# A change to a kernel

A Trainium2 kernel in raw Bass. Each change is traced through the code before it is run; then its result is given, and at the end why.

## The inputs

From the reference program:

~~~python
kernel_name = 'mk_prb_d4_jaxref_r8_d48a6e'
~~~

The reference program's inputs, by name, type and shape:

~~~text
L0_attn_x: float32 [4, 512, 128]
L0_attn_Wq: float32 [128, 128]
L0_attn_Wk: float32 [128, 128]
L0_attn_Wv: float32 [128, 128]
L0_attn_Wo: float32 [128, 128]
L0_attn_W_down_kv: float32 [128, 32]
L0_attn_W_up_k: float32 [32, 128]
L0_attn_W_up_v: float32 [32, 128]
L0_ffn_U1: float32 [128, 32]
L0_ffn_V1: float32 [32, 512]
L0_ffn_b1: float32 [512]
L0_ffn_U2: float32 [512, 32]
L0_ffn_V2: float32 [32, 128]
L0_ffn_b2: float32 [128]
L1_attn_u: float32 [128]
L1_attn_W: float32 [384, 128]
L1_attn_b: float32 [384]
L1_attn_gamma: float32 [128]
L1_attn_beta: float32 [128]
L1_ffn_w_gate: float32 [352, 128]
L1_ffn_w_up: float32 [352, 128]
L1_ffn_w_down: float32 [128, 352]
L2_attn_basis_q: float32 [32, 128]
L2_attn_phase_q: float32 [128, 32]
L2_attn_amp_q: float32 [128, 32]
L2_attn_basis_k: float32 [32, 128]
L2_attn_phase_k: float32 [128, 32]
L2_attn_amp_k: float32 [128, 32]
L2_attn_basis_v: float32 [32, 128]
L2_attn_phase_v: float32 [128, 32]
L2_attn_amp_v: float32 [128, 32]
L2_attn_basis_o: float32 [32, 128]
L2_attn_phase_o: float32 [128, 32]
L2_attn_amp_o: float32 [128, 32]
L2_ffn_router_w: float32 [128, 32]
L2_ffn_w_gate: float32 [32, 128, 96]
L2_ffn_w_up: float32 [32, 128, 96]
L2_ffn_w_down: float32 [32, 96, 128]
L2_ffn_sh_gate: float32 [128, 256]
L2_ffn_sh_up: float32 [128, 256]
L2_ffn_sh_down: float32 [256, 128]
L2_ffn_sh_gate_w: float32 [128, 1]
L3_attn_wq: float32 [128, 128]
L3_attn_bq: float32 [128]
L3_attn_wk: float32 [128, 128]
L3_attn_bk: float32 [128]
L3_attn_wv: float32 [128, 128]
L3_attn_bv: float32 [128]
L3_attn_wo: float32 [128, 128]
L3_attn_bo: float32 [128]
L3_attn_rot_cos: float32 [512, 4]
L3_attn_rot_sin: float32 [512, 4]
L3_ffn_Wg: float32 [128, 16]
L3_ffn_W1: float32 [16, 128, 256]
L3_ffn_b1: float32 [16, 256]
L3_ffn_W11: float32 [16, 128, 256]
L3_ffn_b11: float32 [16, 256]
L3_ffn_W2: float32 [16, 256, 128]
L3_ffn_b2: float32 [16, 128]
L3_ffn_Ws1: float32 [128, 512]
L3_ffn_bs1: float32 [512]
L3_ffn_Ws11: float32 [128, 512]
L3_ffn_bs11: float32 [512]
L3_ffn_Ws2: float32 [512, 128]
L3_ffn_bs2: float32 [128]
~~~

## The kernel

This version passes the check below. Parts that the changes do not touch are left out, as marked.

~~~python
import numpy as np
from contextlib import ExitStack
import concourse.bass as bass
from concourse import mybir
F32 = mybir.dt.float32
BF16 = mybir.dt.bfloat16
I32 = mybir.dt.int32
ALU = mybir.AluOpType
ACT = mybir.ActivationFunctionType
AX = mybir.AxisListType
NB, S, D = 4, 512, 128
NT = NB * S // 128
H, DH = 16, 8
C0 = 10000.0
MAGIC = 12582912.0
NEG = -3.0e38
class Signal:
    def __init__(self, sem, by):
        self.sem, self.by = sem, by
        self.value, self.after = 0, {}
    def up(self, *event):
        self.value += self.by
        self.after[event] = self.value
        return self.sem, self.by
    def mark(self, *event):
        self.after[event] = self.value
class Engine:
    def __init__(self, e, dry=False):
        self.e, self.dry, self.passed = e, dry, {}
    def wait_ge(self, signal, *event):
        value = signal.after.get(event, 0) if self.dry else signal.after[event]
        if value > self.passed.get(signal, 0):
            self.passed[signal] = value
            self.e.wait_ge(signal.sem, value)
    def wait_last(self, signal):
        if signal.value > self.passed.get(signal, 0):
            self.passed[signal] = signal.value
            self.e.wait_ge(signal.sem, signal.value)
class Count:
    def __getattr__(self, name):
        return lambda *a, **k: self
def program(nc, T, out):
    with ExitStack() as ctx:
        build(nc, ctx, T, out)
def build(nc, ctx, T, out):
    def sb(name, shape, dt=F32):
        return ctx.enter_context(nc.sbuf_tensor(name, shape, dt))
    signals = []
    def signal(name, by=1):
        signals.append(Signal(ctx.enter_context(nc.semaphore(name)), by))
        return signals[-1]
    def loads(name):
        return signal("d_" + name, 16)
    X = sb("X", [128, NT, D])
    XN = sb("XN", [128, NT, D])
    XT = sb("XT", [128, NB * S])
    YT = XN[:, :, :].rearrange("p n d -> p (n d)")
    RA = sb("RA", [128, 22528])
    RB = sb("RB", [128, 13824])
    PR = [RA[:, 12288 + 2048 * i:12288 + 2048 * i + 2048].rearrange("p (a k) -> p a k", a=4) for i in range(5)]
# ... lines 61 to 65 left out
    QK = sb("QK", [128, 2, 512])
# ... lines 67 to 72 left out
    R = sb("R", [128, 512])
# ... lines 74 to 87 left out
    wT = sb("wT", [128, 512])
# ... lines 89 to 91 left out
    PS = ctx.enter_context(nc.psum_tensor("PS", [128, 8, 512], F32))
    bank = [PS[:, i, :] for i in range(8)]
# ... lines 94 to 102 left out
    Y = RB[:, 2048:4096].rearrange("p (u j k) -> p u j k", u=2, j=2)
    Hb = RA[:, 8192:12288].rearrange("p (u c k) -> p u c k", u=2, c=4)
    low = RB[0:32, 12288:13824].rearrange("p (u k) -> p u k", u=3)
    def bs(b):
        return slice(512 * b, 512 * b + 512)
    def dram(name, shape, dt=F32):
        return nc.dram_tensor(name, shape, dt, kind="Internal").ap()
# ... lines 110 to 135 left out
    XM = RA[:, 16640:18688].rearrange("p (n d) -> p n d", n=16)
# ... lines 137 to 139 left out
    SC = RA[:, 16400:16432].rearrange("p (u k) -> p u k", u=2)
# ... lines 141 to 143 left out
    FY = RA[:, 20480:22528]
    rw = wsm[:, 0:33]
    bas = W5
    ph, am = W4[:, 0, :], W4[:, 1, :]
    nn, rr = W4[:, 2, :], W4[:, 3, :]
    wT2 = wT[0:96, 0:128]
    woT2 = wT[0:32, 128:256]
    baT2 = wT[:, 256:384]
    w2gu = RB[:, 0:6144].rearrange("p (e i) -> p e i", e=32)
    s2gu = RB[:, 6144:6656]
# ... lines 154 to 156 left out
    IDX = RA[:, 8192:8256].bitcast(I32).rearrange("p (n j) -> p n j", j=4)
    WJ = RA[:, 8256:8320].rearrange("p (n j) -> p n j", j=4)
    TE = RA[0:1, 8320:8416].bitcast(I32)
    SG = RA[:, 8416:8432]
    XG = RA[:, 8448:9216].rearrange("p (u t k) -> p u t k", u=3, t=2)
    HB = RA[:, 9472:9984].rearrange("p (u k) -> p u k", u=2)
    HT = RA[:, 9984:10496].rearrange("p (u c k) -> p u c k", u=2, c=2)
    XGTs = (RB[:, 11008:11520].rearrange("p (u k) -> p u k", u=2), RA[:, 9216:9472].rearrange("p (u k) -> p u k", u=2))
    YOs = (RB[:, 11520:12288].rearrange("p (u k) -> p u k", u=3), RA[:, 10496:10880].rearrange("p (u k) -> p u k", u=3))
    BI = RA[0:54, 10880:11136].bitcast(BF16)
    SELB = RA[0:54, 11136:12288].bitcast(BF16)
    LG = RA[:, 12288:14336]
    VS = RA[:, 14848:15360]
    EQ = RA[:, 15360:15872]
    MB = RA[:, 15872:16128].bitcast(BF16)
    MC = RA[:, 16128:16416].bitcast(BF16)
    CN = RA[:, 16416:16544].rearrange("p (u e) -> p u e", u=4)
    CM = RA[0:1, 16640:19712]
# ... lines 175 to 186 left out
    w3d = RB[:, 9216:13824].rearrange("p (c k) -> p c k", k=128)
    wT3 = wT[:, 256:512].rearrange("p (c k) -> p c k", c=2)
    wr3 = wT[:, 0:256].rearrange("p (c k) -> p c k", c=2)
    rtm = RA[:, 22272:22528]
    ones = R[0:1, :]
# ... lines 192 to 194 left out
    X_IN, CONST, W0, DECAY, ONES, ZERO = loads("x"), loads("const"), loads("w0"), loads("decay"), loads("ones"), loads("zero")
    W1, W1F, W2A, W2, W3A, W3 = loads("w1"), loads("w1f"), loads("w2a"), loads("w2"), loads("w3a"), loads("w3")
    B3, SEL, B2IN, B2UP, B2DN, B3UP, B3DN = (loads(n) for n in ("b3", "sel", "b2in", "b2up", "b2dn", "b3up", "b3dn"))
    SPLIT_OUT = [loads(f"split{i}") for i in range(2)]
    STACK = [loads(f"stack{i}") for i in range(4)]
    MAXROW = [loads(f"maxrow{i}") for i in range(2)]
    SCAT = loads("scatter")
    XGIN = [loads(f"xg{i}") for i in range(3)]
    YOUT = [loads(f"yout{i}") for i in range(3)]
    GATH = [loads(f"gather{i}") for i in range(6)]
    STORE = loads("store")
    XT_P, SCORE, TURN, VALUE, MISC = (signal("pe_" + n) for n in ("xt", "score", "turn", "value", "misc"))
    FF_P, GATE_P, HID, XTURN, HTURN, DOWN = (signal("pe_" + n) for n in ("ff", "gate", "hid", "xturn", "hturn", "down"))
    LN, XT_V, CLIP, ROWMAX, MISC_V, PARTS_V, FIN, XW = (signal("dve_" + n) for n in ("ln", "xt", "clip", "rowmax", "misc", "parts", "fin", "x"))
    FF_V, GATE_V, SCAN, CARRY, ROUTE, GATED, YO_V, COMB = (signal("dve_" + n) for n in ("ff", "gate", "scan", "carry", "route", "gated", "yo", "comb"))
    SQ, XT_A, EXP, EVAC, MISC_A, FF_A, GATE_A, TANH, ROUTE_A = (signal("act_" + n) for n in ("sqrt", "xt", "exp", "evac", "misc", "ff", "gate", "tanh", "route"))
    STEP_H, XG_A, HT_A = signal("act_step"), signal("act_xg"), signal("act_ht")
    SET, PARTS_P, BIAS_P = signal("pool_set"), signal("pool_parts"), signal("pool_bias")
    def beside(layer):
        lag = 2 if layer == 0 else 6
        todo = {}
        for g in range(16):
            n = 4 * g + 4 + lag
            todo.setdefault(n, []).insert(0, ("out4", g))
            todo.setdefault(n + 1, []).insert(0, ("divide", g))
            if g % 4 == 3:
                last = ("otok", "proj", "add") if layer != 2 else ("otok", "proj", "proj2", "add")
                for i, name in enumerate(last):
                    todo.setdefault(n + 2 + i, []).append((name, g // 4))
        if layer:
            for g in range(16):
                todo.setdefault(4 * g + 3, []).append(("max", g))
                todo.setdefault(4 * g + 4, []).append(("maxrow", g))
        for b in range(1, 4):
            for i in range(prep_steps[layer]):
                n = 16 * (b - 1) + 1 + i
                if layer and i == prep_steps[layer] - 1:
                    n = 16 * (b - 1) + 1 + lag
                todo.setdefault(n, []).append(("prep", b, i))
        return todo
    prep_steps = {0: 5, 2: 4, 3: 4}
    side = {layer: beside(layer) for layer in (0, 2, 3)}
    shared = ([(n, s2gu, 256, [s2d[:, c, :] for c in range(2)], None) for n in range(16)],
              [(n, w3gu[:, 16 + s_, :], 256, [w3d[:, 32 + 2 * s_ + c, :] for c in range(2)], 16 + s_) for n in range(16) for s_ in range(2)])
    topk, ntiles, nexps, ffs, dn0s, groups, slows = (4, 2), (NT2, NT3), (32, 16), (96, 256), (6656, 9216), (2, 1), (2, 0)
    items = [len(shared[lx]) + ntiles[lx] // groups[lx] for lx in range(2)]
    def expert_steps(lx):
        nsh, G, ni = len(shared[lx]), groups[lx], items[lx]
        steps = [[("scatter",), ("hidden", 0)], [("gated", 0)]]
        for i in range(ni):
            r = G * (i - nsh + 4)
            steps.append(([("rows", r)] if r >= 0 and r % 2 == 0 and r < ntiles[lx] else []) + [("hturned", i)])
            steps += [[] for _ in range(slows[lx] if i < nsh - 4 else 0)]
            steps.append([("hidden", i + 1)] if i + 1 < ni else [])
            steps.append(([("gated", i + 1)] if i + 1 < ni else []) + ([("turned", i + 2)] if nsh <= i + 2 < ni else []))
            steps.append([("down", i)])
        steps += [[] for _ in range(10)]
        pairs = 16 * topk[lx]
        for i in range(pairs + 6):
            steps.append(([("combine", i - 6)] if i >= 6 else []) + ([("weights",)] if i == pairs and lx == 0 else [])
                         + ([("gather", i)] if i < pairs else []))
            steps.append([])
        return steps
    def spread(steps, rate):
        slots, credit, at = {}, 0.0, 0
        for n in range(72):
            for i in range(4):
                credit += rate
                while credit >= 1.0:
                    credit -= 1.0
                    slots.setdefault((n, i), []).extend(steps[at] if at < len(steps) else [])
                    at += 1
        return slots, [t for s in steps[at:] for t in s]
    plan = {2: spread(expert_steps(0), 1.9), 3: spread(expert_steps(1), 1.65)}
    ff_steps = [[("w", i, s)] for i in range(6) for s in range(10)]
    ff_steps += [[("wt", i)] for i in range(3)]
    for n in range(16):
        if n % 2 == 0:
            ff_steps += [[("x", n, s)] for s in range(10)] + [[("xt", n)]]
        ff_steps += [[("mm", n)]] + [[("h", n, s)] for s in range(12)] + [[("ht", n)]]
        if n % 4 == 3:
            ff_steps += [[("dn", n // 4)]]
    wave_steps = [[("wave", s)] for s in range(11)]
    between = {t: s for t, s in enumerate(wave_steps + ff_steps)}
    def pe_program(pe):
        e = pe.e
        free = [[] for _ in range(8)]
        def claim(bk):
            for what, *event in free[bk]:
                pe.wait_ge(what, *event)
        def turned(bk, sources):
            for j, s in enumerate(sources):
                ins = e.transpose(bank[bk][0:s.shape[-1], j * 128:j * 128 + s.shape[0]], s, ident[0:s.shape[0], 0:s.shape[0]])
            return ins
        def mm(o, l, r, first=True, last=True):
            return e.matmul(o, l, r, start=first, stop=last)
        def to_features(layer):
            pe.wait_ge(CONST, "all")
            for i in range(4):
                claim(4 + i)
                pe.wait_ge(LN, "out", layer, 4 * i + 3)
                turned(4 + i, [XN[:, 4 * i + j, :] for j in range(4)]).then_inc(*XT_P.up(layer, i))
                free[4 + i] = [(XT_A if i % 2 else XT_V, layer, i)]
        def wait_xt(layer, b):
            pe.wait_ge(XT_A if b % 2 else XT_V, layer, b)
        def prep0(b, i):
            claim(7)
            if i == 0:
                wait_xt(0, b)
                pe.wait_ge(CONST, "all")
                mm(bank[7], W4[:, 0, :], XT[:, bs(b)]).then_inc(*MISC.up("q", 0, b))
                free[7] = [(MISC_A, "q", 0, b)]
            elif i == 1:
                pe.wait_ge(MISC_V, "wkv")
# ... lines 309 to 322 left out
        def prep2(b, i):
            claim(7)
            if i == 0:
                wait_xt(2, b)
                pe.wait_ge(MISC_A, "baT")
                mm(bank[7][0:96, :], baT2[:, 0:96], XT[:, bs(b)]).then_inc(*MISC.up("res", b))
                free[7] = [(MISC_A, "res", b)]
            elif i == 1:
                mm(bank[7], wT2[0:32, :], resT[0:32, :]).then_inc(*MISC.up("q", 2, b))
                free[7] = [(MISC_A, "q", 2, b)]
            elif i == 2:
                mm(bank[7], wT2[32:64, :], resT[32:64, :]).then_inc(*MISC.up("k", 2, b))
                free[7] = [(MISC_A, "k", 2, b)]
            else:
                for j in range(4):
                    ins = mm(bank[7][:, 128 * j:128 * j + 128], resT[64:96, 128 * j:128 * j + 128], wT2[64:96, :])
                ins.then_inc(*MISC.up("v", 2, b))
                free[7] = [(MISC_V, "v", 2, b)]
# ... lines 341 to 356 left out
        def back_to_x(layer, b):
            claim(7)
            pe.wait_ge(FIN, layer, b) if layer < 2 else pe.wait_ge(MISC_A, "fin", layer, b)
            turned(7, [fin[:, 128 * j:128 * j + 128] for j in range(4)]).then_inc(*MISC.up("x", layer, b))
            free[7] = [(XW, "x", layer, b)]
        def aside(layer, task):
# ... lines 363 to 365 left out
            elif name == "divide":
                claim(7)
                pe.wait_ge(MISC_A, "out4", layer, g)
                turned(7, [OT4[:, 128 * j:128 * j + 128] for j in range(4)]).then_inc(*MISC.up("out", layer, g))
                free[7] = [(MISC_V, "out", layer, g)]
            elif name == "otok":
                claim(7)
                turned(7, [Otok[:, j, :] for j in range(4)]).then_inc(*MISC.up("otok", layer, g))
                free[7] = [(MISC_A, "otf", layer, g)]
            elif name == "proj":
# ... lines 376 to 379 left out
                elif layer == 2:
                    ins = mm(bank[7][0:32, :], baT2[:, 96:128], OTf[:, :])
                    free[7] = [(MISC_V, "lat", g)]
                else:
# ... lines 384 to 386 left out
            elif name == "proj2":
                claim(7)
                mm(bank[7], woT2[:, :], lat).then_inc(*MISC.up("proj2", g))
                free[7] = [(MISC_A, "fin", 2, g)]
            elif name == "add":
# ... lines 392 to 415 left out
        def attention0():
            for n in range(64 + 8):
                s, h, k = (n // 4) % 4, n % 4, n - 2
                for u in range(2):
# ... lines 420 to 426 left out
                    if 0 <= k < 64:
                        for kt in (2 * u, 2 * u + 1):
                            bk = 4 + kt % 2
                            claim(bk)
                            pe.wait_ge(EXP, 0, k, 3)
                            turned(bk, [PR[k % 3][:, qt, 128 * kt:128 * kt + 128] for qt in range(4)]).then_inc(*TURN.up(k, kt))
                            free[bk] = [(EVAC, 0, k, kt)]
                    for kt in (2 * u, 2 * u + 1):
# ... lines 435 to 437 left out
        def routing(lx, layer):
            ne, w, ncol = nexps[lx], (rw, wg3)[lx], (33, 16)[lx]
            for b in range(4):
                wait_xt(layer, b)
            pe.wait_ge((W2A, W3A)[lx], "all")
            for n in range(16):
                if n % 8 == 0:
# ... lines 445 to 459 left out
        def expert_step(lx, task):
# ... lines 461 to 514 left out
            elif name == "down":
# ... lines 516 to 522 left out
                for g in range(G):
                    o = bank[bk][:, 128 * g:128 * g + 128]
                    r = G * (i - nsh) + g
                    if lx and i < nsh:
                        be = shared[lx][i][4]
                        mm(o, SELB[:, 128 * be:128 * be + 128], B2, True, False)
                    elif lx and not pe.dry:
                        mm(o, SELB[:, bass.ds(rows[r][2], 128)], B2, True, False)
                    for c in range(nc_):
                        lhs = HT[0:m, i % 2, nc_ * g + c, :]
                        if i < nsh:
                            ins = mm(o, lhs, shared[lx][i][3][c], c == 0 and lx == 0, c == nc_ - 1)
                        elif pe.dry:
                            ins = e
                        else:
                            ins = mm(o, lhs, RB[0:m, bass.ds(rows[r][1] + 128 * c, 128)], c == 0 and lx == 0, c == nc_ - 1)
                ins.then_inc(*DOWN.up(lx, i))
                free[bk] = [(XW, "shared", lx, i)] if i < nsh else [(YO_V, lx, i)]
# ... lines 541 to 567 left out
        def feed0(b):
            claim(0)
            wait_xt(0, b)
            pe.wait_ge(W0, "all")
            mm(bank[0][0:32, :], U1, XT[:, bs(b)]).then_inc(*FF_P.up("low", b))
            free[0] = [(FF_V, "low", b)]
            for c in range(4):
                claim(1 + c)
                pe.wait_ge(FF_V, "low", b)
                mm(bank[1 + c], V1[:, 128 * c:128 * c + 128], low[:, b % 2, :]).then_inc(*FF_P.up("hid", b, c))
                free[1 + c] = [(FF_A, b, c)]
        def feed0_out(b):
            claim(5)
            for c in range(4):
                pe.wait_ge(FF_A, b, c)
                ins = mm(bank[5][0:32, :], U2[:, c, :], Hb[:, b % 2, c, :], c == 0, c == 3)
            ins.then_inc(*FF_P.up("down", b))
            free[5] = [(FF_V, "down", b)]
            claim(6)
            pe.wait_ge(FF_V, "down", b)
            mm(bank[6], V2, low[:, 2, :]).then_inc(*FF_P.up("out", b))
            free[6] = [(FF_V, "out", b)]
        to_features(0)
        for i in range(5):
            prep0(0, i)
        feed0(0)
        for b in range(4):
            if b < 3:
                feed0(b + 1)
            feed0_out(b)
        attention0()
        MISC.mark("end0")
        for i in range(4):
            claim(4 + i)
            pe.wait_ge(LN, "out2", 4 * i + 3)
            turned(4 + i, [XM[:, 4 * i + j, :] for j in range(4)]).then_inc(*XT_P.up(1, i))
            free[4 + i] = [(XT_V, 1, i)]
        claim(0)
        pe.wait_ge(W1, "all")
        turned(0, [Wl1[:, c, :] for c in range(3)]).then_inc(*GATE_P.up("w"))
        free[0] = [(GATE_A, "w")]
        for b in range(4):
            for c in range(3):
                claim(c)
                pe.wait_ge(GATE_A, "w")
                pe.wait_ge(XT_V, 1, b)
                mm(bank[c], WT1[:, c, :], XT[:, bs(b)]).then_inc(*GATE_P.up(b, c))
                free[c] = [(GATE_A, b, c) if c else (GATE_V, b, 0)]
        def feed1(task):
            name = task[0]
            if name == "wave" and task[1] == 9:
                claim(0)
                pe.wait_ge(FF_V, "wave", 9)
                turned(0, [am[:, 0:96], am[:, 96:128]]).then_inc(*MISC.up("wT"))
                free[0] = [(MISC_A, "woT")]
            elif name == "wave" and task[1] == 10:
                claim(1)
                pe.wait_ge(W2A, "all")
                turned(1, [bas[0:96, 0, :], bas[0:32, 1, :]]).then_inc(*MISC.up("baT"))
                free[1] = [(MISC_A, "baT")]
            elif name == "wt":
                i = task[1]
                claim(0)
                pe.wait_ge(FF_V, "w", 5, 9)
                if i < 2:
                    turned(0, [(wg_r, wu_r)[i][:, c, :] for c in range(3)]).then_inc(*FF_P.up("wt", i))
                else:
                    turned(0, [wd_r[:, 128 * c:128 * c + (128 if c < 2 else 96)] for c in range(3)]).then_inc(*FF_P.up("wt", i))
                free[0] = [(FF_A, "wt", i)]
            elif name == "xt":
                n = task[1]
                claim(7)
                pe.wait_ge(FF_V, "x", n, 9)
                turned(7, [xq[:, n, :], xq[:, n + 1, :]]).then_inc(*FF_P.up("xt", n))
                free[7] = [(FF_A, "xt", n)]
            elif name == "mm":
                n = task[1]
                u = n % 2
                claim(u)
                pe.wait_ge(FF_A, "wt", 2)
                pe.wait_ge(FF_A, "xt", n - u)
                mm(bank[u][:, 0:352], xqT[:, 128 * n:128 * n + 128], wgT).then_inc(*FF_P.up("gate", n))
                claim(2 + u)
                mm(bank[2 + u][:, 0:352], xqT[:, 128 * n:128 * n + 128], wuT).then_inc(*FF_P.up("up", n))
                free[u], free[2 + u] = [(FF_V, "h", n, 0)], [(FF_V, "h", n, 1)]
            elif name == "ht":
                n = task[1]
                u = n % 2
                claim(4 + u)
                pe.wait_ge(FF_V, "h", n, 11)
                turned(4 + u, [hq[:, u, 128 * c:128 * c + (128 if c < 2 else 96)] for c in range(3)]).then_inc(*FF_P.up("ht", n))
                free[4 + u] = [(FF_A, "ht", n)]
            elif name == "dn":
                b = task[1]
                claim(6)
                pe.wait_ge(FF_A, "ht", 4 * b + 3)
                for c in range(3):
                    m = 128 if c < 2 else 96
                    ins = mm(bank[6], wdT[0:m, c, :], hT[0:m, c, :], c == 0, c == 2)
                ins.then_inc(*FF_P.up("dn", b))
                free[6] = [(FF_A, "dn", b)]
        for t in range(S):
            for task in between.get(t, ()):
                feed1(task)
        for b in range(4):
# ... lines 673 to 680 left out
        pe.wait_ge(W3A, "all")
        turned(0, [W4[:, i, :] for i in range(4)]).then_inc(*MISC.up("w3"))
        free[0] = [(MISC_V, "w3")]
        for i in range(4):
# ... lines 685 to 687 left out
    def dve_program(dve):
# ... lines 689 to 704 left out
        def scaled(n, source, target, *event):
            e.tensor_scalar(target[:, n, :], source[:, n, :], mv[:, n, 0:1], rs[:, n:n + 1], ALU.subtract, ALU.mult).then_inc(*LN.up(*event))
        def x_last(n):
            if n in written:
                dve.wait_ge(XW, *written[n])
        def to_features(layer):
            for i in (0, 2):
                dve.wait_ge(XT_P, layer, i)
                e.tensor_copy(XT[:, 512 * i:512 * i + 512], bank[4 + i]).then_inc(*XT_V.up(layer, i))
        def values(layer, b):
# ... lines 715 to 717 left out
            if layer < 3:
                e.tensor_copy(V9[:, b % 2, :, :, 0:8], bank[7].rearrange("p (a h d) -> p a h d", a=4, d=8)).then_inc(*MISC_V.up("v", layer, b))
                return
            v7 = bank[7].rearrange("p (a k g d) -> p a k g d", a=4, k=4, g=4)
            vo = V9[:, b % 2, :, :, :].rearrange("p k (a r) s -> p a k r s", r=4)
# ... lines 723 to 726 left out
        def split(layer, b):
            dve.wait_ge(MISC_A, "k", layer, b)
            if b:
                dve.wait_ge(SPLIT_OUT[(b - 1) % 2], layer, b - 1)
            e.tensor_copy(parts[:, 0, :, :], QK[:, :, :]).then_inc(*PARTS_V.up())
            dve.wait_last(PARTS_V)
            e.tensor_tensor(QK[:, :, :], QK[:, :, :], parts[:, 0, :, :], ALU.subtract).then_inc(*PARTS_V.up())
            dve.wait_last(PARTS_V)
            e.tensor_copy(parts[:, 1, :, :], QK[:, :, :]).then_inc(*PARTS_V.up())
            dve.wait_last(PARTS_V)
            e.tensor_tensor(parts[:, 2, :, :], QK[:, :, :], parts[:, 1, :, :], ALU.subtract).then_inc(*PARTS_V.up(layer, b))
        def back_to_x(layer, b):
            dve.wait_ge(MISC, "x", layer, b)
            for n in range(4 * b, 4 * b + 4):
                x_last(n)
                written[n] = ("x", layer, b)
            xv = X[:, 4 * b:4 * b + 4, :].rearrange("p n d -> p (n d)")
            e.tensor_tensor(xv, bank[7], xv, ALU.add).then_inc(*XW.up("x", layer, b))
# ... lines 745 to 811 left out
        def routing(lx, layer):
            ne, k, ncol, ntile = nexps[lx], topk[lx], (33, 16)[lx], ntiles[lx]
            L = LG[:, 0:16 * 40].rearrange("p (n e) -> p n e", n=16)
            E = LG[:, 640:640 + 16 * 36].rearrange("p (n e) -> p n e", n=16)
            M = LG[:, 1280:1280 + 16 * 40].rearrange("p (n e) -> p n e", n=16)
            M8 = LG[:, 1920:2048].rearrange("p (n e) -> p n e", n=16)
            ex = 8 - k
            def up(*event):
                return ROUTE.up(*event)
# ... lines 821 to 939 left out
        def attention(layer):
            lx = layer - 2
            slots, rest = plan[layer]
            for n in range(64 + 8 + 6):
                for i in range(4):
                    if n < 64:
                        g, c = n // 4, 4 * (n % 4) + i
                        if c == 0 and g >= 3:
                            dve.wait_ge(ROWMAX, "split", layer, g - 3)
                        dve.wait_ge(SCORE, layer, "max", n, i)
# ... lines 950 to 956 left out
        def low_in(b):
            dve.wait_ge(FF_P, "low", b)
            if b >= 2:
                dve.wait_ge(FF_P, "hid", b - 2, 3)
            e.tensor_copy(low[:, b % 2, :], bank[0][0:32, :]).then_inc(*FF_V.up("low", b))
# ... lines 962 to 1005 left out
        def quant(s, ngrp, dst, src, *event):
            v, m, am_, ri = qv[:, 0:16 * ngrp], qm[:, 0:16 * ngrp], qsc[:, 0:ngrp], qsc[:, ngrp:2 * ngrp]
            s3, v3, d3 = (x.rearrange("p (g k) -> p g k", k=16) for x in (src, v, dst))
            dve.wait_last(FF_V)
            if s == 0:
                ins = e.tensor_reduce(am_, s3, AX.X, ALU.max, apply_absolute_value=True)
            elif s == 1:
                ins = e.tensor_scalar(am_, am_, 1.0 / 6.0, 1e-12, ALU.mult, ALU.max)
            elif s == 2:
                ins = e.reciprocal(ri, am_)
            elif s == 3:
                ins = e.tensor_scalar(ri, ri, 1.0 - 2.0 ** -23, None, ALU.mult)
            elif s == 4:
                ins = e.tensor_tensor(v3, s3, ri.unsqueeze(2).broadcast_to([128, ngrp, 16]), ALU.mult)
            elif s == 5:
                ins = e.tensor_scalar(m.bitcast(I32), v.bitcast(I32), 0x7F800000, None, ALU.bitwise_and)
            elif s == 6:
                ins = e.tensor_scalar(m, m, 1.0, 1.5 * 2.0 ** 22, ALU.max, ALU.mult)
            elif s == 7:
                ins = e.tensor_tensor(v, v, m, ALU.add)
            elif s == 8:
                ins = e.tensor_tensor(v, v, m, ALU.subtract)
            else:
                ins = e.tensor_tensor(d3, v3, am_.unsqueeze(2).broadcast_to([128, ngrp, 16]), ALU.mult)
            ins.then_inc(*FF_V.up(*event))
        two_pi = 2.0 * np.pi
        c1 = 6.28125
        c2 = float(np.float32(np.float16(two_pi - c1)))
        c3 = float(two_pi - c1 - c2)
        def wave(s):
            if s in (6, 10):
                return
            dve.wait_last(FF_V)
            if s == 0:
                dve.wait_ge(W2A, "all")
                ins = e.tensor_scalar(nn, ph, 1.0 / two_pi, MAGIC, ALU.mult, ALU.add)
            elif s == 1:
                ins = e.tensor_scalar(nn, nn, MAGIC, None, ALU.subtract)
            elif s in (2, 3, 4):
                ins = e.scalar_tensor_tensor(out=rr, in0=nn, scalar=-(c1, c2, c3)[s - 2], in1=ph if s == 2 else rr, op0=ALU.mult, op1=ALU.add)
            elif s == 5:
                ins = e.tensor_scalar(rr, rr, np.float32(3.1415925).item(), np.float32(-3.1415925).item(), ALU.min, ALU.max)
            elif s == 7:
                dve.wait_ge(MISC_A, "sin")
                ins = e.tensor_tensor(nn, nn, nn, ALU.mult)
            elif s == 8:
                ins = e.tensor_scalar(nn, nn, -2.0, 1.0, ALU.mult, ALU.add)
            else:
                ins = e.tensor_tensor(am, am, nn, ALU.mult)
            ins.then_inc(*FF_V.up("wave", s))
        def feed1(task):
            name = task[0]
            if name == "wave":
                wave(task[1])
            elif name == "w":
                i, s = task[1:]
                dve.wait_ge(W1F, "all")
                if i < 4:
                    quant(s, 12, RB[:, 192 * i:192 * i + 192], RB[:, 192 * i:192 * i + 192], "w", i, s)
                else:
                    quant(s, 11, wd_r[:, 176 * (i - 4):176 * (i - 3)], wd_r[:, 176 * (i - 4):176 * (i - 3)], "w", i, s)
            elif name == "x":
                n, s = task[1:]
                c = slice(128 * n, 128 * n + 256)
                quant(s, 16, xqf[:, c], xnf[:, c], "x", n, s)
            elif name == "h":
                n, s = task[1:]
                u = n % 2
                if s == 0:
                    dve.wait_ge(FF_A, "tanh", n)
                    e.scalar_tensor_tensor(out=hs[:, u, :], in0=hs[:, u, :], scalar=1.0, in1=bank[u][:, 0:352],
                                           op0=ALU.add, op1=ALU.mult).then_inc(*FF_V.up("h", n, 0))
                elif s == 1:
                    dve.wait_ge(FF_P, "up", n)
                    dve.wait_ge(FF_V, "h", n, 0)
                    e.scalar_tensor_tensor(out=hs[:, u, :], in0=hs[:, u, :], scalar=0.5, in1=bank[2 + u][:, 0:352],
                                           op0=ALU.mult, op1=ALU.mult).then_inc(*FF_V.up("h", n, 1))
                else:
                    if s == 11 and n >= 2:
                        dve.wait_ge(FF_P, "ht", n - 2)
                    quant(s - 2, 22, hq[:, u, :], hs[:, u, :], "h", n, s)
        dve.wait_last(LN)
        dve.wait_last(GATE_V)
        for t in range(S):
# ... lines 1090 to 1094 left out
            e.tensor_copy(D1[:, t + 1, :, 0], sc.rearrange("p (b e) -> p b e", e=4)[:, :, 2]).then_inc(*CARRY.up(t))
            for task in between.get(t, ()):
                feed1(task)
        dve.wait_last(CARRY)
        for b in range(4):
            dve.wait_ge(FF_A, "dn", b)
            if b:
                dve.wait_ge(MISC, "x", 1, b - 1)
# ... lines 1103 to 1123 left out
        dve.wait_ge(MISC, "proj2", 3)
        e.tensor_copy(wT[:, 256:512], bank[0][:, 256:512]).then_inc(*MISC_V.up("w3"))
        def rope(dst, src, np_, *event):
            s4 = src.rearrange("p (g j r) -> p g j r", j=4, r=2)
# ... lines 1128 to 1142 left out
        dve.wait_ge(W3A, "all")
        rope(wT[:, 0:256], fin[:, 0:256], 128)
        rope(br3, brow[:, 0:256], 1, "rope")
        split(3, 0)
# ... lines 1147 to 1150 left out
    def act_program(act):
        e = act.e
        def root(layer):
            act.wait_ge(LN, "var", layer)
            e.sqrt(sd[:, :], sd[:, :]).then_inc(*SQ.up(layer))
        def to_features(layer):
            for i in (1, 3):
                act.wait_ge(XT_P, layer, i)
                e.copy(XT[:, 512 * i:512 * i + 512], bank[4 + i]).then_inc(*XT_A.up(layer, i))
        def prep0(b, i):
            if i == 0:
# ... lines 1162 to 1166 left out
            elif i == 1:
                act.wait_ge(MISC, "kv", b)
                e.copy(R[:, :], bank[7]).then_inc(*MISC_A.up("kv", b))
            elif i == 2:
                act.wait_ge(MISC, "lat", b)
                e.copy(lat, bank[7][0:32, :]).then_inc(*MISC_A.up("lat", b))
            elif i == 3:
                act.wait_ge(MISC, "k", 0, b)
                e.copy(QK[:, 1, :], bank[7]).then_inc(*MISC_A.up("k", 0, b))
        def prep2(b, i):
            if i == 0:
                act.wait_ge(MISC, "res", b)
                e.copy(resT[:, :], bank[7][0:96, :]).then_inc(*MISC_A.up("res", b))
            elif i == 1:
                act.wait_ge(MISC, "q", 2, b)
                if b:
                    act.wait_ge(PARTS_V, 2, b - 1)
                e.mul(QK[:, 0, :], bank[7], DH ** -0.5).then_inc(*MISC_A.up("q", 2, b))
            elif i == 2:
                act.wait_ge(MISC, "k", 2, b)
                e.copy(QK[:, 1, :], bank[7]).then_inc(*MISC_A.up("k", 2, b))
        def prep3(b, i):
            if i < 2:
# ... lines 1190 to 1201 left out
        def aside(layer, task):
# ... lines 1203 to 1205 left out
            elif name == "out4":
                act.wait_ge(VALUE, layer, g)
                if g:
                    act.wait_ge(MISC, "out", layer, g - 1)
                e.copy(OT4[:, :], bank[6 if layer == 0 else 7]).then_inc(*MISC_A.up("out4", layer, g))
            elif name == "otok":
                act.wait_ge(MISC, "otok", layer, g)
                if g:
                    act.wait_ge(MISC, "proj", layer, g - 1)
                if layer == 0 and g == 0:
                    act.wait_ge(SET, "trib")
                if layer < 3:
                    ins = e.copy(OTf[:, :], bank[7])
                else:
                    ins = e.copy(OTf[:, :].rearrange("p (t g) -> p g t", g=16), bank[7].rearrange("p (g t) -> p g t", g=16))
                ins.then_inc(*MISC_A.up("otf", layer, g))
            elif (name == "proj" and layer == 3) or name == "proj2":
                act.wait_ge(MISC, name, *((layer, g) if layer == 3 else (g,)))
                if g:
                    act.wait_ge(MISC, "x", layer, g - 1)
                e.copy(fin[:, :], bank[7]).then_inc(*MISC_A.up("fin", layer, g))
            elif name == "maxrow":
                act.wait_ge(MISC, "maxrow", layer, g)
                if g >= 2:
                    act.wait_ge(MAXROW[g % 2], layer, g - 2)
                e.copy(mT[:, g % 2, :], bank[7].bitcast(BF16)[0:48, 0:128]).then_inc(*MISC_A.up("maxrow", layer, g))
        def attention0():
            for n in range(64 + 8):
                k = n - 2
                for u in range(2):
                    if 0 <= k < 64:
                        if u == 0 and k >= 6:
                            act.wait_ge(VALUE, 0, (k - 6) // 4)
                        for kt in (2 * u, 2 * u + 1):
                            act.wait_ge(TURN, k, kt)
                            e.copy(PT0[k % 6][:, kt, :], bank[4 + kt % 2]).then_inc(*EVAC.up(0, k, kt))
                    if n < 64:
                        if u == 0 and n >= 3:
                            act.wait_ge(TURN, n - 3, 3)
                        act.wait_ge(CLIP, "max", n, u)
# ... lines 1246 to 1249 left out
        def expert_step(lx, task):
            name = task[0]
            nsh, G, f = len(shared[lx]), groups[lx], ffs[lx]
            if name == "hidden":
# ... lines 1254 to 1260 left out
                e.activation(HB[:, i % 2, 0:f * G].rearrange("p (g k) -> p g k", g=G), v[:, :, 0, :], ACT.Tanh, scale=0.5).then_inc(*TANH.up(lx, i))
            elif name == "turned":
                i = task[1]
                act.wait_ge(XTURN, lx, i)
                if i - nsh >= 2:
                    act.wait_ge(HID, lx, i - 2)
                e.copy(XGTs[lx][:, i % 2, :], bank[2][:, 0:128 * G]).then_inc(*XG_A.up(lx, i))
            elif name == "hturned":
                i = task[1]
# ... lines 1270 to 1273 left out
                if i >= 2:
                    act.wait_ge(DOWN, lx, i - 2)
                e.copy(HT[0:m, i % 2, 0:c, :], bank[2][0:m, 0:128 * c].rearrange("p (c k) -> p c k", k=128)).then_inc(*HT_A.up(lx, i))
        def attention(layer):
            lx = layer - 2
            slots, rest = plan[layer]
            for n in range(64 + 8 + 6):
                k = n - 6
                for i in range(4):
                    if 0 <= k < 64:
                        if k == 0 and i == 0:
                            act.wait_ge(ROUTE, "done", lx)
                            act.wait_ge(BIAS_P, "all")
                            act.wait_ge(B3UP, "all")
                            act.wait_ge(B2UP, "all")
                        if k >= 6 and i == 0:
                            act.wait_ge(VALUE, layer, (k - 6) // 4)
                        if k == 5 and i == 0:
                            act.wait_ge(SCAT, lx, "all")
                        act.wait_ge(SCORE, layer, "w", k, i)
# ... lines 1294 to 1300 left out
        def gelu(b):
            for c in range(4):
                act.wait_ge(FF_P, "hid", b, c)
                if b >= 2:
                    act.wait_ge(FF_P, "down", b - 2)
                e.activation(Hb[:, b % 2, c, :], bank[1 + c], ACT.Gelu_apprx_tanh, bias=b1c[:, c:c + 1]).then_inc(*FF_A.up(b, c))
        root(0)
        to_features(0)
        for i in range(4):
            prep0(0, i)
        act.wait_ge(W0, "all")
        for b in range(4):
            gelu(b)
        attention0()
        EXP.mark("end0")
        root(1)
        root("1b")
        act.wait_ge(GATE_P, "w")
        e.copy(WT1[:, :, :].rearrange("p c k -> p (c k)"), bank[0][:, 0:384]).then_inc(*GATE_A.up("w"))
        act.wait_ge(W1, "all")
        for b in range(4):
            for c in (1, 2):
                act.wait_ge(GATE_P, b, c)
                if c == 2:
                    act.wait_ge(GATE_V, b, 1)
                elif b:
                    act.wait_ge(GATE_V, b - 1, 2)
                e.activation(sg, bank[c], ACT.Sigmoid, bias=bl1[:, c:c + 1]).then_inc(*GATE_A.up(b, c))
        def feed1(task):
            name = task[0]
            if name == "wave" and task[1] == 6:
                act.wait_ge(FF_V, "wave", 5)
                e.activation(nn, rr, ACT.Sin, scale=0.5).then_inc(*MISC_A.up("sin"))
            elif name == "wave" and task[1] == 9:
                act.wait_ge(MISC, "wT")
                e.copy(wT2[:, :], bank[0][0:96, 0:128]).then_inc(*MISC_A.up())
                e.copy(woT2[:, :], bank[0][0:32, 128:256]).then_inc(*MISC_A.up("woT"))
            elif name == "wave" and task[1] == 10:
                act.wait_ge(MISC, "baT")
                e.copy(baT2[:, 0:96], bank[1][:, 0:96]).then_inc(*MISC_A.up())
                e.copy(baT2[:, 96:128], bank[1][:, 128:160]).then_inc(*MISC_A.up("baT"))
            elif name == "wt":
                i = task[1]
                act.wait_ge(FF_P, "wt", i)
                if i < 2:
                    e.copy((wgT, wuT)[i], bank[0][:, 0:352]).then_inc(*FF_A.up("wt", i))
                else:
                    e.copy(wdT[:, 0:2, :], bank[0][:, 0:256].rearrange("p (c k) -> p c k", c=2)).then_inc(*FF_A.up())
                    e.copy(wdT[0:96, 2, :], bank[0][0:96, 256:384]).then_inc(*FF_A.up("wt", 2))
            elif name == "xt":
                n = task[1]
                act.wait_ge(FF_P, "xt", n)
                e.copy(xqT[:, 128 * n:128 * n + 256], bank[7][:, 0:256]).then_inc(*FF_A.up("xt", n))
            elif name == "mm":
                n = task[1]
                act.wait_ge(FF_P, "gate", n)
                if n >= 2:
                    act.wait_ge(FF_V, "h", n - 2, 11)
                e.activation(hs[:, n % 2, :], bank[n % 2][:, 0:352], ACT.Tanh, scale=0.5).then_inc(*FF_A.up("tanh", n))
            elif name == "ht":
                n = task[1]
                u, j = n % 2, n % 4
                act.wait_ge(FF_P, "ht", n)
                if n >= 4:
                    act.wait_ge(FF_P, "dn", n // 4 - 1)
                e.copy(hT[:, 0:2, 128 * j:128 * j + 128], bank[4 + u][:, 0:256].rearrange("p (c k) -> p c k", c=2)).then_inc(*FF_A.up())
                e.copy(hT[0:96, 2, 128 * j:128 * j + 128], bank[4 + u][0:96, 256:384]).then_inc(*FF_A.up("ht", n))
            elif name == "dn":
                b = task[1]
                act.wait_ge(FF_P, "dn", b)
                e.copy(FY[:, 512 * b:512 * b + 512], bank[6]).then_inc(*FF_A.up("dn", b))
        act.wait_ge(GATE_V, 3, 2)
        e.activation(D1[:, 0, :, 1:3], a0[:, :].unsqueeze(2).broadcast_to([128, 4, 2]), ACT.Tanh).then_inc(*TANH.up(0))
        for t in range(S):
            if t + 1 < S:
                act.wait_ge(SCAN, t)
                sv = SC[:, t % 2, :].rearrange("p (b e) -> p b e", e=4)
                e.activation(D1[:, t + 1, :, 1:3], sv[:, :, 3:4].broadcast_to([128, 4, 2]), ACT.Tanh).then_inc(*TANH.up(t + 1))
            for task in between.get(t, ()):
                feed1(task)
        FF_A.mark("end1")
        root(2)
        to_features(2)
        for i in range(4):
            prep2(0, i)
        act.wait_ge(ROUTE, "logits", 0, 1)
        L = LG[:, 0:16 * 40].rearrange("p (n e) -> p n e", n=16)
        E = LG[:, 640:640 + 16 * 36].rearrange("p (n e) -> p n e", n=16)
        e.activation(E[:, :, 32], L[:, :, 32], ACT.Sigmoid).then_inc(*ROUTE_A.up("gate"))
        act.wait_ge(ROUTE, "shifted", 0)
        e.activation(E[:, :, 0:32], L[:, :, 0:32], ACT.Exp).then_inc(*ROUTE_A.up("exp", 0))
        attention(2)
        root(3)
        to_features(3)
        for i in range(4):
            prep3(0, i)
        act.wait_ge(ROUTE, "shifted", 1)
        e.activation(E[:, :, 0:16], L[:, :, 0:16], ACT.Exp).then_inc(*ROUTE_A.up("exp", 1))
# ... lines 1399 to 1401 left out
        def parts_of(b):
            pool.wait_ge(MISC_A, "k", 0, b)
            if b:
                pool.wait_ge(SPLIT_OUT[(b - 1) % 2], 0, b - 1)
            e.tensor_copy(parts[:, 0, :, :], QK[:, :, :]).then_inc(*PARTS_P.up())
            pool.wait_last(PARTS_P)
            e.tensor_tensor(QK[:, :, :], QK[:, :, :], parts[:, 0, :, :], ALU.subtract).then_inc(*PARTS_P.up())
            pool.wait_last(PARTS_P)
            e.tensor_copy(parts[:, 1, :, :], QK[:, :, :]).then_inc(*PARTS_P.up())
            pool.wait_last(PARTS_P)
            e.tensor_tensor(parts[:, 2, :, :], QK[:, :, :], parts[:, 1, :, :], ALU.subtract).then_inc(*PARTS_P.up(b))
# ... lines 1413 to 1433 left out
        def attention(layer):
            slots, rest = plan[layer]
            for n in range(64 + 8):
                for i in range(4):
                    for task in slots.get((n, i), ()):
                        expert_step(layer - 2, task)
            for task in rest:
                expert_step(layer - 2, task)
# ... lines 1442 to 1479 left out
        e.tensor_tensor(BPu[:, 2, :], BFu, BPu[:, 1, :], ALU.subtract).then_inc(*BIAS_P.up("all"))
# ... lines 1481 to 1485 left out
    def sp_program(sp):
        e = sp.e
        def split_out(layer, b):
            sp.wait_ge(PARTS_V, layer, b) if layer else sp.wait_ge(PARTS_P, b)
            if layer < 3:
                e.dma_start(scr[(0, None, 4)[layer] + b], parts[:, :, :, :]).then_inc(*SPLIT_OUT[b % 2].up(layer, b))
                return
            for g in range(16):
                e.dma_start(scr3[b][:, :, :, :, g, :].rearrange("d c w h t -> d (c w h) t"),
                            parts[8 * g:8 * g + 8, :, :, :].rearrange("p c w (h t) -> p (c w h) t", t=32)).then_inc(*SPLIT_OUT[b % 2].up(layer, b))
# ... lines 1496 to 1597 left out
        sp.wait_ge(GATE_P, 3, 2)
        e.dma_start(rw[:, 0:32], T["L2_ffn_router_w"]).then_inc(*W2A.up())
        e.dma_start(rw[:, 32:33], T["L2_ffn_sh_gate_w"]).then_inc(*W2A.up())
        for i, n in enumerate("qkv"):
            e.dma_start(bas[32 * i:32 * i + 32, 0, :], T["L2_attn_basis_" + n]).then_inc(*W2A.up())
        e.dma_start(bas[0:32, 1, :], T["L2_attn_basis_o"]).then_inc(*W2A.up())
        for i, n in enumerate("qkvo"):
            e.dma_start(ph[:, 32 * i:32 * i + 32], T["L2_attn_phase_" + n]).then_inc(*W2A.up())
            e.dma_start(am[:, 32 * i:32 * i + 32], T["L2_attn_amp_" + n]).then_inc(*W2A.up("all"))
        sp.wait_ge(MISC, "x", 1, 3)
        sp.wait_ge(FF_A, "end1")
# ... lines 1609 to 1655 left out
    def _(e):
        pe_program(Engine(e))
    @block.vector
    def _(e):
        dve_program(Engine(e))
    @block.scalar
    def _(e):
        act_program(Engine(e))
    @block.gpsimd
    def _(e):
        pool_program(Engine(e))
    @block.sync
    def _(e):
        sp_program(Engine(e))
_INS = ['L0_attn_x', 'L0_attn_Wq', 'L0_attn_Wk', 'L0_attn_Wv', 'L0_attn_Wo', 'L0_attn_W_down_kv', 'L0_attn_W_up_k',
# ... lines 1671 to 1679 left out
def constants():
    i = np.arange(S, dtype=np.float32)
    decay = np.exp(np.float32(-0.01 * 0.01) * np.abs(i[:, None] - i[None, :])).astype(np.float32)
    sel3 = (np.arange(18 * 128)[None, :] // 128 == np.arange(54)[:, None] % 18).astype(np.float32)
    tri = np.triu(np.ones((128, 128), np.float32), 1)
    iota = np.arange(96, dtype=np.float32)[None, :]
    return {"k_ident": np.eye(128, dtype=np.float32), "k_decay": decay, "k_tri": tri, "k_iota": iota, "k_sel3": sel3}
def kernel(**inputs):
# ... lines 1688 to 1693 left out
    for name in _INS:
        a = _np.ascontiguousarray(inputs[name])
        arrays[f"in_{name}"] = a
        args[name] = nc.dram_tensor(f"in_{name}", a.shape, _mybir.dt.from_np(a.dtype), kind="ExternalInput").ap()
    for name, a in constants().items():
        arrays[name] = a
        args[name] = nc.dram_tensor(name, a.shape, _mybir.dt.from_np(a.dtype), kind="ExternalInput").ap()
    o = nc.dram_tensor("out_0", (NB, S, D), _mybir.dt.float32, kind="ExternalOutput").ap()
# ... lines 1702 to 1705 left out
~~~

## The check

Each version is built for the chip and then run in the instruction-level simulator with its race detector on. The run must end, and the outputs must be finite and agree with the reference within bounds. A version can fail by a data race, a semaphore race, a deadlock, NaN or inf, wrong values, a read of memory that it has not written, or a refusal by the build. The simulator fills memory that was never written with NaN and refuses most reads of bytes that still belong to an earlier tile.

## Change 1, to the kernel above

~~~diff
--- before.py
+++ after.py
@@ -266,16 +266,52 @@
                     at += 1
         return slots, [t for s in steps[at:] for t in s]
     plan = {2: spread(expert_steps(0), 1.9), 3: spread(expert_steps(1), 1.65)}
-    ff_steps = [[("w", i, s)] for i in range(6) for s in range(10)]
-    ff_steps += [[("wt", i)] for i in range(3)]
-    for n in range(16):
-        if n % 2 == 0:
-            ff_steps += [[("x", n, s)] for s in range(10)] + [[("xt", n)]]
-        ff_steps += [[("mm", n)]] + [[("h", n, s)] for s in range(12)] + [[("ht", n)]]
-        if n % 4 == 3:
-            ff_steps += [[("dn", n // 4)]]
-    wave_steps = [[("wave", s)] for s in range(11)]
-    between = {t: s for t, s in enumerate(wave_steps + ff_steps)}
+    between = {}
+    def place(t, *tasks):
+        between.setdefault(t, []).extend(tasks)
+    for i in range(6):
+        for s_ in range(10):
+            place(10 * i + s_, ("w", i, s_))
+    for i in range(3):
+        place(60 + 4 * i, ("wt", i))
+        place(63 + 4 * i, ("wtc", i))
+    for s_ in range(10):
+        place(60 + s_, ("x", 0, s_))
+    place(70, ("xt", 0))
+    place(75, ("xtc", 0), ("mm", 0), ("mm", 1))
+    place(82, ("tanh", 0))
+    place(84, ("tanh", 1))
+    for s_ in range(6):
+        place(71 + s_, ("wave", s_))
+    place(79, ("sin",))
+    for s_ in range(3):
+        place(80 + s_, ("wave", 7 + s_))
+    place(83, ("wave_t",))
+    place(89, ("wave_c",))
+    for pair in range(8):
+        n, t = 2 * pair, 100 + 36 * pair
+        if pair:
+            place(t + 1, ("htc", n - 1))
+            if n % 4 == 0:
+                place(t + 2, ("dn", n // 4 - 1))
+                place(t + 8, ("dnc", n // 4 - 1))
+            place(t + 4, ("tanh", n + 1))
+        if pair < 7:
+            for s_ in range(10):
+                place(t + s_, ("x", n + 2, s_))
+            place(t + 10, ("xt", n + 2))
+            place(t + 15, ("xtc", n + 2), ("mm", n + 2))
+            place(t + 23, ("tanh", n + 2))
+            place(t + 25, ("mm", n + 3))
+        for s_ in range(12):
+            place(t + 10 + s_, ("h", n, s_))
+            place(t + 22 + s_, ("h", n + 1, s_))
+        place(t + 22, ("ht", n))
+        place(t + 26, ("htc", n))
+        place(t + 34, ("ht", n + 1))
+    place(400, ("htc", 15))
+    place(402, ("dn", 3))
+    place(408, ("dnc", 3))
     def pe_program(pe):
         e = pe.e
         free = [[] for _ in range(8)]
@@ -615,12 +651,11 @@
                 free[c] = [(GATE_A, b, c) if c else (GATE_V, b, 0)]
         def feed1(task):
             name = task[0]
-            if name == "wave" and task[1] == 9:
+            if name == "wave_t":
                 claim(0)
                 pe.wait_ge(FF_V, "wave", 9)
                 turned(0, [am[:, 0:96], am[:, 96:128]]).then_inc(*MISC.up("wT"))
                 free[0] = [(MISC_A, "woT")]
-            elif name == "wave" and task[1] == 10:
                 claim(1)
                 pe.wait_ge(W2A, "all")
                 turned(1, [bas[0:96, 0, :], bas[0:32, 1, :]]).then_inc(*MISC.up("baT"))
@@ -1033,8 +1068,6 @@
         c2 = float(np.float32(np.float16(two_pi - c1)))
         c3 = float(two_pi - c1 - c2)
         def wave(s):
-            if s in (6, 10):
-                return
             dve.wait_last(FF_V)
             if s == 0:
                 dve.wait_ge(W2A, "all")
@@ -1328,18 +1361,17 @@
                 e.activation(sg, bank[c], ACT.Sigmoid, bias=bl1[:, c:c + 1]).then_inc(*GATE_A.up(b, c))
         def feed1(task):
             name = task[0]
-            if name == "wave" and task[1] == 6:
+            if name == "sin":
                 act.wait_ge(FF_V, "wave", 5)
                 e.activation(nn, rr, ACT.Sin, scale=0.5).then_inc(*MISC_A.up("sin"))
-            elif name == "wave" and task[1] == 9:
+            elif name == "wave_c":
                 act.wait_ge(MISC, "wT")
                 e.copy(wT2[:, :], bank[0][0:96, 0:128]).then_inc(*MISC_A.up())
                 e.copy(woT2[:, :], bank[0][0:32, 128:256]).then_inc(*MISC_A.up("woT"))
-            elif name == "wave" and task[1] == 10:
                 act.wait_ge(MISC, "baT")
                 e.copy(baT2[:, 0:96], bank[1][:, 0:96]).then_inc(*MISC_A.up())
                 e.copy(baT2[:, 96:128], bank[1][:, 128:160]).then_inc(*MISC_A.up("baT"))
-            elif name == "wt":
+            elif name == "wtc":
                 i = task[1]
                 act.wait_ge(FF_P, "wt", i)
                 if i < 2:
@@ -1347,17 +1379,17 @@
                 else:
                     e.copy(wdT[:, 0:2, :], bank[0][:, 0:256].rearrange("p (c k) -> p c k", c=2)).then_inc(*FF_A.up())
                     e.copy(wdT[0:96, 2, :], bank[0][0:96, 256:384]).then_inc(*FF_A.up("wt", 2))
-            elif name == "xt":
+            elif name == "xtc":
                 n = task[1]
                 act.wait_ge(FF_P, "xt", n)
                 e.copy(xqT[:, 128 * n:128 * n + 256], bank[7][:, 0:256]).then_inc(*FF_A.up("xt", n))
-            elif name == "mm":
+            elif name == "tanh":
                 n = task[1]
                 act.wait_ge(FF_P, "gate", n)
                 if n >= 2:
                     act.wait_ge(FF_V, "h", n - 2, 11)
                 e.activation(hs[:, n % 2, :], bank[n % 2][:, 0:352], ACT.Tanh, scale=0.5).then_inc(*FF_A.up("tanh", n))
-            elif name == "ht":
+            elif name == "htc":
                 n = task[1]
                 u, j = n % 2, n % 4
                 act.wait_ge(FF_P, "ht", n)
@@ -1365,7 +1397,7 @@
                     act.wait_ge(FF_P, "dn", n // 4 - 1)
                 e.copy(hT[:, 0:2, 128 * j:128 * j + 128], bank[4 + u][:, 0:256].rearrange("p (c k) -> p c k", c=2)).then_inc(*FF_A.up())
                 e.copy(hT[0:96, 2, 128 * j:128 * j + 128], bank[4 + u][0:96, 256:384]).then_inc(*FF_A.up("ht", n))
-            elif name == "dn":
+            elif name == "dnc":
                 b = task[1]
                 act.wait_ge(FF_P, "dn", b)
                 e.copy(FY[:, 512 * b:512 * b + 512], bank[6]).then_inc(*FF_A.up("dn", b))
~~~

### Trace

1. The diff, hunk by hunk.
 - Schedule: `ff_steps`, `wave_steps` and the one-task-per-`t` map go. `between` becomes a dict of lists filled by `place(t, ...)`. ACT work gets its own names and slots: `wtc`, `xtc`, `tanh`, `htc`, `dnc`, `sin`, `wave_c`.
 - PE `feed1`: the wave transposes `wT` (bank 0) and `baT` (bank 1) merge under `wave_t`.
 - DVE `wave`: the early return for s = 6 and 10 goes.
 - ACT `feed1`: `wave` 6 becomes `sin`. `wave` 9 and 10 merge into `wave_c`, which writes `wT2`, `woT2` and `baT2` from banks 0 and 1. `wt`, `xt`, `mm`, `ht` and `dn` become `wtc`, `xtc`, `tanh`, `htc` and `dnc`.
 - No tile, shape, semaphore or operand is new.

2. Names. Does each placed task reach its handler?
 - PE handles `wave_t`, `wt`, `xt`, `mm`, `ht`, `dn`.
 - DVE handles `wave`, `w`, `x`, `h`.
 - ACT handles `sin`, `wave_c`, `wtc`, `xtc`, `tanh`, `htc`, `dnc`.
 - `wave` is placed with s = 0..5 at t = 71..76 and s = 7..9 at t = 80..82, so the removed return for 6 and 10 is never needed.
 All names match, and the last slot, 408, is below S = 512.

3. DVE scratch. `qv`, `qm` and `qsc` are shared by every `quant`, so do two ten-step runs interleave?
 - `w` fills 0..59 and `x` 0 fills 60..69.
 - Pair 0 (t = 100): `x` 2 at 100..109, `h` 0 at 110..121, `h` 1 at 122..133.
 - Pair 1 (t = 136): `x` 4 at 136..145. Pair 7 (t = 352): `h` 14 at 362..373, `h` 15 at 374..385, with no `x`.
 The runs are disjoint, and `dve.wait_last(FF_V)` orders each step after the one before. This closes.

4. Weight turns on bank 0. `wt` sits at 60, 64, 68 and `wtc` at 63, 67, 71. PE `wt` 1 claims bank 0 through `(FF_A, "wt", 0)`, which ACT raises at 63. ACT's wait there is `FF_P "wt" 0`, raised by PE's t = 60 task, and that one needs `FF_V "w", 5, 9` from DVE t = 59. No later slot is needed, so this chain moves forward.

5. First gate and up products. `place(75, ("xtc", 0), ("mm", 0), ("mm", 1))`: PE `mm` 0 waits for `FF_A "wt" 2` (ACT, 71) and `FF_A "xt" 0` (ACT, 75). It fills banks 0 and 2; `mm` 1 fills banks 1 and 3. Each then executes `free[u], free[2 + u] = [(FF_V, "h", n, 0)], [(FF_V, "h", n, 1)]`. Afterwards:
 - free[0] = `(FF_V, "h", 0, 0)`
 - free[1] = `(FF_V, "h", 1, 0)`
 Both banks are now held until DVE's `h` steps, at t = 110 for n = 0 and t = 122 for n = 1.

6. The wave turn. `place(83, ("wave_t",))` follows both `mm` in PE's stream. Its first statement is `claim(0)`, which waits on `FF_V "h", 0, 0`. Does an earlier PE wait already cover that value? With B the FF_V value before the loop, DVE raises it as follows:
 - `w`: 60 steps, to B+60
 - `x` 0: 10 steps, to B+70
 - `wave`: 9 steps, so "wave", 9 is B+79
 - `x` 2: 10 steps at t = 100..109, to B+89
 - `h` 0, 0 at t = 110: B+90
 PE's largest earlier FF_V target in this stream is `x` 0, 9 = B+70. `passed` does not skip the wait, and PE stops before the `wT` transpose until DVE reaches t = 110.

7. Who waits on PE meanwhile? ACT's `place(89, ("wave_c",))` begins with `act.wait_ge(MISC, "wT")`, and that increment belongs to the transpose behind `claim(0)`. ACT's stream is in order: the Trainium skill gives ScalarE a strict FIFO queue. So after its t = 89 scan instruction, which raises `TANH.up(90)`, ACT stops. `TANH.up(91)` comes only at ACT's t = 90.

8. Can DVE reach t = 110 without ACT? In the recurrence ACT does `act.wait_ge(SCAN, t)` and writes `D1[:, t + 1, :, 1:3]`, raising `TANH.up(t + 1)`. DVE writes the other column of the same step, `D1[:, t + 1, :, 0]`, under CARRY. DVE's consuming lines 1090 to 1094 are left out, so their wait is not visible. ACT's printed lines do show that the values for step t + 1 come from ACT once per step, through the only printed signal for them. A scan at step 91 ordered after its input therefore needs `TANH(91)`. DVE can finish t = 90 and then waits at t = 91, nineteen steps short of `h` 0, 0.

9. Could some other route release bank 0? `tanh` 0 sits at ACT 82 and `tanh` 1 at 84, both ahead of 89, so the `tanh` that `h` 0 needs is already there. What is missing is DVE's own slot 110, which lies beyond the recurrence steps fed by ACT. The cycle is:
 - PE at `wave_t` waits for DVE's `h` 0, 0 (t = 110).
 - DVE at about t = 91 waits for ACT's `TANH(91)`.
 - ACT at t = 89 waits for PE's `wT`.
 Bank 1 would need `h` 1, 0 (t = 122) as well, so the second half of `wave_t` meets the same obstacle.
 In the version before, the wave tasks ran at t = 0..10, ahead of every `mm`. There `claim(0)` met only the gate stage's release, `(GATE_V, 3, 0)`, so no such cycle arose.

10. Remaining places, briefly.
 - `hs` half u: `tanh` 2 at t = 123 waits for `h` 0, 11 (t = 121). This closes.
 - `mm` 3 at t = 125 claims bank 3 through `h` 1, 1 (t = 123). This closes.
 - `htc` 4 at t = 198 waits for `FF_P "dn", 0`, placed at 174. This closes.
 - `hq` half u: `h` 2, 11 waits for `FF_P "ht", 0`, placed at 122. This closes.

11. Weighing. The bank 0 claim in `wave_t` closes a three-engine wait cycle on every schedule, since it follows from program order and not from timing. No data fault was found ahead of it. The one unseen link is DVE's wait on TANH, which the printed recurrence requires. The forecast is a hang at about t = 90 of the layer 1 scan, before any output is written.

Verdict before the run: it deadlocks (chance of passing: 3 in 100).

### Result

The version deadlocked.

~~~text
DeadlockException: Deadlock detected!
simulate(): machine quiescent with 33 timeline(s) still parked — deadlock:
  core 0 I-12771: parked on SemWait { wait: SyncWait { sync_type: semaphore, id: 175, ant_name: Some("act_tanh"), wait_mode: sem_ge_imm, wait_value: Some(92), wait_reg: None }, receive_overhead_ns: 11 }
  core 0 I-20060: parked on SemWait { wait: SyncWait { sync_type: semaphore, id: 145, ant_name: Some("pe_misc"), wait_mode: sem_ge_imm, wait_value: Some(49), wait_reg: None }, receive_overhead_ns: 8 }
  core 0 I-23295: parked on SemWait { wait: SyncWait { sync_type: semaphore, id: 113, ant_name: Some("d_sel"), wait_mode: sem_ge_imm, wait_value: Some(16), wait_reg: None }, receive_overhead_ns: 35 }
[cut]
~~~

## Trying a fix

Steps 5 to 9 found it: PE's `claim(0)` in `wave_t` needs `h` 0, 0. `act_tanh` 92 is TANH(91), likely DVE's scan wait; `pe_misc` 49 is likely ACT's wait for "wT". `d_sel` 16 is a follower, and the message is cut. Banks 4 and 5 are free until `ht`.

~~~diff
--- before.py
+++ after.py
@@ -653,12 +653,12 @@
             name = task[0]
             if name == "wave_t":
-                claim(0)
+                claim(4)
                 pe.wait_ge(FF_V, "wave", 9)
-                turned(0, [am[:, 0:96], am[:, 96:128]]).then_inc(*MISC.up("wT"))
-                free[0] = [(MISC_A, "woT")]
-                claim(1)
+                turned(4, [am[:, 0:96], am[:, 96:128]]).then_inc(*MISC.up("wT"))
+                free[4] = [(MISC_A, "woT")]
+                claim(5)
                 pe.wait_ge(W2A, "all")
-                turned(1, [bas[0:96, 0, :], bas[0:32, 1, :]]).then_inc(*MISC.up("baT"))
-                free[1] = [(MISC_A, "baT")]
+                turned(5, [bas[0:96, 0, :], bas[0:32, 1, :]]).then_inc(*MISC.up("baT"))
+                free[5] = [(MISC_A, "baT")]
             elif name == "wt":
                 i = task[1]
@@ -1367,9 +1367,9 @@
             elif name == "wave_c":
                 act.wait_ge(MISC, "wT")
-                e.copy(wT2[:, :], bank[0][0:96, 0:128]).then_inc(*MISC_A.up())
-                e.copy(woT2[:, :], bank[0][0:32, 128:256]).then_inc(*MISC_A.up("woT"))
+                e.copy(wT2[:, :], bank[4][0:96, 0:128]).then_inc(*MISC_A.up())
+                e.copy(woT2[:, :], bank[4][0:32, 128:256]).then_inc(*MISC_A.up("woT"))
                 act.wait_ge(MISC, "baT")
-                e.copy(baT2[:, 0:96], bank[1][:, 0:96]).then_inc(*MISC_A.up())
-                e.copy(baT2[:, 96:128], bank[1][:, 128:160]).then_inc(*MISC_A.up("baT"))
+                e.copy(baT2[:, 0:96], bank[5][:, 0:96]).then_inc(*MISC_A.up())
+                e.copy(baT2[:, 96:128], bank[5][:, 128:160]).then_inc(*MISC_A.up("baT"))
             elif name == "wtc":
                 i = task[1]
~~~

At slot 83 banks 4 and 5 owe only the `XT_V` copies of layer 1, so the transposes run and `wave_c` at 89 gets "wT" and "baT". `ht` 0 at 122 and `ht` 1 at 134 then claim through `woT` and `baT`, raised at 89. Signal counts stay the same. The remaining risk is an alias in left-out lines between the later wave buffers and the feed-forward buffers, which the deadlock could have hidden. Chance of passing: 85 in 100.

The patched version passed the check.

The run confirms that with the two turns in banks 4 and 5 the version ends with agreeing values; no alias that the forecast feared was caught. The patched version was not run on a chip. The patch cures the cycle and keeps every slot of the new schedule. Moving `mm` 0 and 1 behind `wave_t`, with `tanh` 0 and 1 behind `wave_c`, would be another place to mend.

## Why change 1 failed

The deciding rule comes from the code: each engine runs its stream in order, and a claim waits for the release that the bank's latest user left in `free`. Before the change the wave turns came ahead of every `mm`, so banks 0 and 1 owed only the gate stage's releases. These are real semaphore waits, so a chip would hang as well (not run).

The trace in hindsight. Steps 6 to 8 decided it: the bank 0 claim, ACT's wait on `wT`, and DVE halting at t = 91. The recounts hold: 60 + 10 + 9 + 10 increments precede `h` 0, 0, which is B+90, and 110 - 91 is nineteen.

Step 8 rested on left-out DVE lines for the TANH wait; the parked wait in the message bears it out. The PE wait in step 6 does not show in the message but follows from the printed code. The closed checks in steps 3, 4 and 10 concern parts that the patched version keeps.

To carry over. When tasks are re-timed inside an in-order loop, recompute for each moved PSUM claim which release it now waits for and at which trip, and check that no engine needed to reach that trip is waiting for work that the claimant issues only after the claim.
